# A change to a kernel

A Trainium2 kernel in Tile. Each change is traced through the code before it is run; then its result is given, and at the end why.

## The inputs

From the reference program:

~~~python
kernel_name = 'mk_adj_preln_d4_adj_256_7b1ac9'
~~~

The reference program's inputs, by name, type and shape:

~~~text
x: float32 [128, 128, 256]
adj: float32 [128, 128]
L0_gnn_edge_bias: float32 [128, 256]
L0_gnn_gate_weight: float32 [256, 1]
L0_gnn_bias_gate: float32 [128, 1]
L0_gnn_out_edge_bias: float32 [128, 256]
L0_gnn_out_gate_weight: float32 [256, 1]
L0_gnn_out_bias_gate: float32 [128, 1]
L0_gnn_loop_gate: float32 [256, 1]
L1_gnn_Wqkv: float32 [256, 768]
L1_gnn_Wo: float32 [256, 256]
L2_gnn_W1: float32 [256, 512]
L2_gnn_W2: float32 [512, 1024]
L2_gnn_W3: float32 [1024, 256]
L3_gnn_W1: float32 [512, 256]
L3_gnn_b1: float32 [512]
L3_gnn_g1: float32 [512]
L3_gnn_be1: float32 [512]
L3_gnn_W2: float32 [256, 512]
L3_gnn_b2: float32 [256]
L3_gnn_g2: float32 [256]
L3_gnn_be2: float32 [256]
~~~

## The kernel

This version passes the check below.

~~~python
from contextlib import ExitStack
import concourse.bass as bass
import concourse.tile as tile
from concourse import mybir
from concourse.masks import make_identity
from concourse._compat import with_exitstack
FP = mybir.dt.float32
AF = mybir.ActivationFunctionType
ALU = mybir.AluOpType
AX = mybir.AxisListType
PSUM = bass.MemoryType.PSUM
DRAM = bass.MemoryType.DRAM
P = 128
LN_EPS = 1e-5
BN_EPS = 1e-5
NEG = -1e30
@with_exitstack
def kernel_body(
    ctx: ExitStack,
    tc: tile.TileContext,
    x: bass.AP,
    adj: bass.AP,
    edge_bias: bass.AP,
    gate_weight: bass.AP,
    bias_gate: bass.AP,
    out_edge_bias: bass.AP,
    out_gate_weight: bass.AP,
    out_bias_gate: bass.AP,
    loop_gate: bass.AP,
    Wqkv: bass.AP,
    Wo: bass.AP,
    W1: bass.AP,
    W2: bass.AP,
    W3: bass.AP,
    bW1: bass.AP,
    b1: bass.AP,
    g1: bass.AP,
    be1: bass.AP,
    bW2: bass.AP,
    b2: bass.AP,
    g2: bass.AP,
    be2: bass.AP,
    out: bass.AP,
):
    nc = tc.nc
    B, N, D = x.shape
    G = 4
    NG = B // G
    T = G * N
    DC = D // P
    H1 = W1.shape[1]
    HC1 = H1 // P
    H2 = W2.shape[1]
    HC2 = H2 // P
    F1 = bW1.shape[0]
    FC = F1 // P
    assert N == P and T == 512 and D == 256 and H1 == 512 and B % G == 0
    const = ctx.enter_context(tc.tile_pool(name="const", bufs=1))
    scratch = ctx.enter_context(tc.tile_pool(name="scratch", bufs=1, space=DRAM))
    psum = ctx.enter_context(tc.tile_pool(name="psum", bufs=8, space=PSUM))
    def bank(shape, name):
        return psum.tile(shape, FP, tag="bank", name=name)
    def rows(w):
        return w.rearrange("(c p) f -> p c f", p=P)
    ident = const.tile([P, P], FP, name="ident")
    make_identity(nc, ident)
    adj_sb = const.tile([P, P], FP, name="adj_sb")
    nc.sync.dma_start(adj_sb, adj)
    zs = ExitStack()
    zp = zs.enter_context(tc.tile_pool(name="zp", bufs=2, side="right"))
    ZT = {}
    passA = ExitStack()
    weights = passA.enter_context(tc.tile_pool(name="weights", bufs=1))
    xin = passA.enter_context(tc.tile_pool(name="xin", bufs=4))
    X = {}
    def load_x(g):
        X[g] = xin.tile([P, G, D], FP, tag="x", name=f"x_{g}")
        nc.sync.dma_start(X[g], x[g * G : (g + 1) * G].rearrange("b n d -> n b d"))
    load_x(0)
    w1 = weights.tile([P, DC, H1], FP, name="w1")
    w2 = weights.tile([P, HC1, H2], FP, name="w2")
    w3 = weights.tile([P, HC2, D], FP, name="w3")
    eb = weights.tile([P, D], FP, name="eb")
    oeb = weights.tile([P, D], FP, name="oeb")
    gw = weights.tile([P, 3, D], FP, name="gw")
    gb = const.tile([P, 3], FP, name="gb")
    nhalf = const.tile([P, 8], FP, name="nhalf")
    adjT = const.tile([P, P], FP, name="adjT")
    ain = const.tile([P, P], FP, name="ain")
    aout = const.tile([P, P], FP, name="aout")
    maskb = const.tile([P, P], FP, name="maskb")
    a2T = const.tile([P, P], FP, name="a2T")
    ahT = const.tile([P, P], FP, name="ahT")
    m_qk = weights.tile([P, DC, D], FP, name="m_qk")
    w_vo = weights.tile([P, DC, D], FP, name="w_vo")
    bw1T = weights.tile([P, DC, F1], FP, name="bw1T")
    NV = 3 * FC + 3 * DC
    vecs = const.tile([P, NV], FP, name="vecs")
    stats1 = const.tile([P, FC, NG, 6], FP, name="stats1")
    stats2 = const.tile([P, DC, NG, 6], FP, name="stats2")
    nc.gpsimd.memset(nhalf, -0.5)
    nc.gpsimd.memset(gb, 0.0)
    for i, v in enumerate((gate_weight, out_gate_weight, loop_gate)):
        nc.scalar.dma_start(
            gw[:, i, :], bass.AP(tensor=v.tensor, offset=v.offset, ap=[[0, P], [1, D]])
        )
    nc.scalar.dma_start(gb[:, 0:1], bias_gate)
    nc.scalar.dma_start(gb[:, 1:2], out_bias_gate)
    w = passA.enter_context(tc.tile_pool(name="work", bufs=2))
    small = passA.enter_context(tc.tile_pool(name="small", bufs=4))
    wide1 = w.tile([P, HC2 * T], FP, tag="h2T", name="wide1", bufs=1)
    wide2 = w.tile([P, 3 * HC2 * T // 4], FP, tag="h2s", name="wide2", bufs=1)
    taken = {}
    def part_of(tile_, *shape):
        n = 1
        for k in shape:
            n *= k
        at = taken.get(id(tile_), 0)
        taken[id(tile_)] = at + n
        flat = tile_[:, at : at + n]
        return flat.rearrange("p (a b) -> p a b", a=shape[0]) if len(shape) == 2 else flat
    wqkv, wT = part_of(wide2, DC, 3 * D), part_of(wide2, 3 * DC, D)
    wo = part_of(wide1, DC, D)
    bw1, bw2, bw2t = part_of(wide1, FC, D), part_of(wide1, DC, F1), part_of(wide1, FC, D)
    an, anT, dscr, f = (part_of(wide1, P) for _ in range(4))
    pos = dscr
    vrow = small.tile([NV, P], FP, name="vrow", bufs=1)
    deg = small.tile([P, 4], FP, name="deg", bufs=1)
    dinv = small.tile([P, 1], FP, name="dinv", bufs=1)
    nc.sync.dma_start(wqkv, rows(Wqkv))
    nc.sync.dma_start(wo, rows(Wo))
    nc.sync.dma_start(eb, edge_bias)
    nc.sync.dma_start(oeb, out_edge_bias)
    load_x(1)
    nc.sync.dma_start(w1, rows(W1))
    nc.sync.dma_start(w2, rows(W2))
    load_x(2)
    nc.sync.dma_start(w3, rows(W3))
    nc.sync.dma_start(bw1, rows(bW1))
    nc.sync.dma_start(bw2, rows(bW2))
    at = 0
    for v in (b1, g1, be1, b2, g2, be2):
        k = v.shape[0] // P
        nc.sync.dma_start(vrow[at : at + k, :], v.rearrange("(c p) -> c p", p=P))
        at += k
    def inv_sqrt(dst, src, eps):
        if eps:
            nc.vector.tensor_scalar(dst, src, eps, None, ALU.add)
            src = dst
        nc.gpsimd.tensor_tensor(dst, src, nhalf[:, : dst.shape[1]], ALU.pow)
    BW2T = scratch.tile([P, FC, D], FP, name="BW2T")
    def turned(dst, src, nr, name):
        ncol = src.shape[-1] // P
        for c in range(ncol):
            pt = bank([P, nr, P], f"{name}_{c}")
            for r in range(nr):
                nc.tensor.transpose(pt[:, r, :], src[:, r, c * P : (c + 1) * P], ident)
            nc.scalar.copy(dst[:, c, :].rearrange("p (r q) -> p r q", r=nr), pt)
    pa = bank([P, P], "pa")
    nc.tensor.transpose(pa, adj_sb, ident)
    nc.vector.tensor_copy(adjT, pa)
    for dst, src in ((ain, adj_sb), (aout, adjT)):
        nc.vector.tensor_scalar(pos, src, 0.0, None, ALU.is_gt)
        nc.vector.scalar_tensor_tensor(f, src, 0.0, pos, ALU.min, ALU.add)
        nc.vector.tensor_tensor(dst, f, adj_sb, ALU.mult)
    SETS = {}
    def prepare():
        turned(wT, wqkv, DC, "wqkvT")
        for dst, l0, right, name in (
            (m_qk, 0, wT[:, DC : 2 * DC, :], "pqk"),
            (w_vo, 2 * DC, wo, "pvo"),
        ):
            for i in range(DC):
                pw = bank([P, D], f"{name}_{i}")
                for j in range(DC):
                    nc.tensor.matmul(
                        pw, wT[:, l0 + j, i * P : (i + 1) * P], right[:, j, :],
                        start=(j == 0), stop=(j == DC - 1),
                    )
                nc.scalar.copy(dst[:, i, :], pw)
        yield
        nc.gpsimd.affine_select(
            out=maskb, in_=adj_sb, compare_op=ALU.is_ge, fill=NEG, base=0,
            pattern=[[-1, P]], channel_multiplier=1,
        )
        SETS["q"], SETS["v"] = seven_of(m_qk, "m_qk"), seven_of(w_vo, "w_vo")
        yield
        nc.vector.tensor_tensor(a2T, adjT, adjT, ALU.mult)
        SETS["1"] = seven_of(w1, "w1")
        yield
        SETS["2"] = seven_of(w2, "w2")
        SETS["3"] = seven_of(w3, "w3")
        yield
        turned(bw1T, bw1, FC, "bw1T")
        turned(bw2t, bw2, DC, "bw2T")
        nc.sync.dma_start(BW2T, bw2t)
        yield
        nc.vector.tensor_tensor(an, adj_sb, ident, ALU.add)
        nc.vector.tensor_tensor(anT, adjT, ident, ALU.add)
        nc.vector.tensor_reduce(deg[:, 0:1], anT, AX.X, ALU.add)
        nc.vector.tensor_reduce(deg[:, 1:2], an, AX.X, ALU.add)
        nc.vector.scalar_tensor_tensor(
            dscr, an, 1.0, ident, ALU.mult, ALU.mult, accum_out=deg[:, 2:3]
        )
        nc.vector.tensor_tensor(deg[:, 3:4], deg[:, 0:1], deg[:, 1:2], ALU.add)
        nc.vector.tensor_tensor(deg[:, 3:4], deg[:, 3:4], deg[:, 2:3], ALU.subtract)
        inv_sqrt(dinv, deg[:, 3:4], 0.0)
        nc.vector.tensor_scalar(an, an, dinv, None, ALU.mult)
        ph = bank([P, P], "ph")
        nc.tensor.transpose(ph, an, ident)
        nc.vector.tensor_scalar(ahT, ph, dinv, None, ALU.mult)
        pv = bank([P, NV], "pv")
        nc.tensor.transpose(pv, vrow, ident[:NV, :NV])
        nc.vector.tensor_copy(vecs, pv)
        yield
        SETS["b"] = seven_of(bw1T, "bw1T")
    o1 = 3 * FC
    b1_c, g1_c, be1_c = (vecs[:, i * FC : (i + 1) * FC] for i in range(3))
    b2_c, g2_c, be2_c = (vecs[:, o1 + i * DC : o1 + (i + 1) * DC] for i in range(3))
    LAST = NG - 1
    Z = [scratch.tile([P, FC, T], FP, name=f"z_{g}") for g in range(NG)]
    X3 = [scratch.tile([P, G, D], FP, name=f"x3_{g}") for g in range(NG)]
    def norm(g, layer):
        xt = X[g]
        st = small.tile([P, G, 6], FP, tag="st", name=f"st{layer}_{g}")
        mv = small.tile([P, G, 2], FP, tag="mv", name=f"mv{layer}_{g}")
        for b in range(G):
            nc.vector.bn_stats(st[:, b, :], xt[:, b, :])
        for b in range(G):
            nc.vector.bn_aggr(mv[:, b, :], st[:, b, :])
        rs = small.tile([P, G], FP, tag="rs", name=f"rs{layer}_{g}")
        inv_sqrt(rs, mv[:, :, 1], LN_EPS)
        sh = small.tile([P, G], FP, tag="sh", name=f"sh{layer}_{g}")
        nc.vector.scalar_tensor_tensor(sh, mv[:, :, 0], -1.0, rs, ALU.mult, ALU.mult)
        h = w.tile([P, G, D], FP, tag="h", name=f"h{layer}_{g}", bufs=3)
        for b in range(G):
            nc.scalar.activation(
                h[:, b, :], xt[:, b, :], AF.Relu, bias=sh[:, b : b + 1], scale=rs[:, b : b + 1]
            )
        return h
    def mixed(dst, src, aT, name):
        for c in range(src.shape[-1] // P):
            pm = bank([P, G, P], f"{name}_{c}")
            for b in range(G):
                nc.tensor.matmul(
                    pm[:, b, :], src[:, b, c * P : (c + 1) * P], aT, start=True, stop=True
                )
            nc.vector.tensor_copy(dst[:, c, :], pm.rearrange("p b n -> p (b n)"))
    def quarters(a):
        k, t = a.shape[1] // 2, a.shape[2] // 2
        return a[:, :k, :t], a[:, k:, :t], a[:, :k, t:], a[:, k:, t:]
    def seven_of(b, name):
        b11, b21, b12, b22 = quarters(b)
        extra = weights.tile([P, 3, b.shape[1] // 2, b.shape[2] // 2], FP, name=f"{name}_s")
        t1, t2, t4n = (extra[:, i] for i in range(3))
        nc.gpsimd.tensor_tensor(t1, b12, b11, ALU.subtract)
        nc.gpsimd.tensor_tensor(t2, b22, t1, ALU.subtract)
        nc.gpsimd.tensor_tensor(t4n, b21, t2, ALU.subtract)
        nc.gpsimd.tensor_tensor(b12, b22, b12, ALU.subtract)
        return b11, b21, b22, t4n, t1, t2, b12
    def sums(engine, a, extra, s3=None):
        a11, a12, a21, a22 = a
        s3 = a21 if s3 is None else s3
        s1, s2, s4 = (extra[:, i] for i in range(3))
        engine.tensor_tensor(s1, a21, a22, ALU.add)
        engine.tensor_tensor(s2, s1, a11, ALU.subtract)
        engine.tensor_tensor(s4, a12, s2, ALU.subtract)
        engine.tensor_tensor(s3, a11, a21, ALU.subtract)
        return a11, a12, s4, a22, s1, s2, s3
    def quarters_t(aT):
        return quarters(aT)
    def rows_by_half(a_r, b_r, wide):
        def product(r, pb, first):
            nk = a_r[r].shape[1]
            for rr in range(2):
                for c in range(nk):
                    nc.tensor.matmul(
                        pb[:, rr, :], a_r[r][:, c, rr * P : (rr + 1) * P], b_r[r][:, c, :wide],
                        start=(first and rr == 0 and c == 0), stop=(c == nk - 1),
                        skip_group_check=True,
                    )
        return product
    def columns_by_half(a_r, b_r, j0):
        def product(r, pb, first):
            nk = a_r[r].shape[1]
            for jj in range(2):
                at = (j0 + jj) * P
                for c in range(nk):
                    nc.tensor.matmul(
                        pb[:, jj, :], b_r[r][:, c, at : at + P], a_r[r][:, c, :],
                        start=(first and jj == 0 and c == 0), stop=(c == nk - 1),
                        skip_group_check=True,
                    )
        return product
    def seven(product, put, shape, name):
        def kept(pb, i):
            t = w.tile(shape, FP, tag="kept", name=f"{name}_t{i}", bufs=6)
            nc.scalar.copy(t, pb)
            return t
        px = bank(shape, f"{name}_x")
        product(0, px, True)
        t1 = kept(px, 1)
        yield
        py = bank(shape, f"{name}_y")
        product(1, py, True)
        put((0, 0), py, t1)
        yield
        pz = bank(shape, f"{name}_z")
        product(4, pz, True)
        t5 = kept(pz, 5)
        yield
        product(5, px, False)
        t2 = kept(px, 2)
        yield
        product(2, pz, False)
        put((0, 1), pz, t2)
        yield
        product(6, px, False)
        put((1, 1), px, t5)
        yield
        product(3, px, False)
        put((1, 0), px, None)
        yield
    def layer0(g):
        xt = X[g]
        h = norm(g, 0)
        yield
        gl = small.tile([P, G, 3], FP, tag="gl", name=f"gl_{g}")
        gs = w.tile([P, D], FP, tag="gs", name=f"gs_{g}", bufs=1)
        for b in range(G):
            for i in range(3):
                nc.vector.scalar_tensor_tensor(
                    gs, h[:, b, :], 1.0, gw[:, i, :], ALU.mult, ALU.mult,
                    accum_out=gl[:, b, i : i + 1],
                )
            if b == 1:
                yield
        nc.vector.tensor_tensor(gl, gl, gb[:, None, :].to_broadcast([P, G, 3]), ALU.add)
        gt = small.tile([P, G, 3], FP, tag="gt", name=f"gt_{g}")
        nc.scalar.activation(gt, gl, AF.Sigmoid)
        yield
        um = w.tile([P, 2, G, D], FP, tag="um", name=f"m_{g}", bufs=1)
        bias = um[:, 0]
        cmb, cmbT = (
            um[:, 1, 2 * k : 2 * k + 2, :].rearrange("p a (b n) -> p (a b) n", n=P) for k in range(2)
        )
        for b in range(G):
            nc.scalar.activation(bias[:, b, :], eb, AF.Copy, scale=gt[:, b, 0:1])
            nc.scalar.activation(cmb[:, b, :], ain, AF.Copy, scale=gt[:, b, 0:1])
            nc.vector.scalar_tensor_tensor(
                cmb[:, b, :], aout, gt[:, b, 1:2], cmb[:, b, :], ALU.mult, ALU.add
            )
            nc.vector.scalar_tensor_tensor(
                cmb[:, b, :], ident, gt[:, b, 2:3], cmb[:, b, :], ALU.mult, ALU.add
            )
        yield
        for b in range(G):
            nc.vector.scalar_tensor_tensor(
                bias[:, b, :], oeb, gt[:, b, 1:2], bias[:, b, :], ALU.mult, ALU.add
            )
        pc = bank([P, G, P], f"pc_{g}")
        for b in range(G):
            nc.tensor.transpose(pc[:, b, :], cmb[:, b, :], ident)
        nc.vector.tensor_copy(cmbT, pc)
        yield
        for q in range(G // 2):
            pm = bank([P, 2, D], f"pm_{g}_{q}")
            for r in range(2):
                b = 2 * q + r
                nc.tensor.matmul(pm[:, r, :], cmbT[:, b, :], h[:, b, :], start=True, stop=True)
            half = slice(2 * q, 2 * q + 2)
            nc.vector.tensor_tensor(bias[:, half, :], pm, bias[:, half, :], ALU.add)
        yield
        nc.vector.scalar_tensor_tensor(xt, bias, 0.0, xt, ALU.max, ALU.add)
        yield
    def layer1(g):
        xt = X[g]
        h = norm(g, 1)
        yield
        hT = w.tile([P, DC, T], FP, tag="dT", name=f"hT_{g}", bufs=2)
        for c in range(DC):
            pt = bank([P, G, P], f"pt_{g}_{c}")
            for b in range(G):
                nc.tensor.transpose(pt[:, b, :], h[:, b, c * P : (c + 1) * P], ident)
            nc.scalar.copy(hT[:, c, :], pt.rearrange("p b n -> p (b n)"))
        ex = w.tile([P, 4, 1, T // 2], FP, tag="ex", name=f"hs_{g}", bufs=2)
        hs = sums(nc.vector, quarters_t(hT), ex, ex[:, 3])
        yield
        qv = w.tile([P, 2, DC, 2, D], FP, tag="qv", name=f"qv_{g}", bufs=1)
        def product(r, pb, first):
            nc.tensor.matmul(
                pb[:, 0, :], SETS["q"][r][:, 0, :], hs[r][:, 0, :],
                start=first, stop=True, skip_group_check=True,
            )
            for rr in range(2):
                nc.tensor.matmul(
                    pb[:, 1, rr * P : (rr + 1) * P], hs[r][:, 0, rr * P : (rr + 1) * P],
                    SETS["v"][r][:, 0, :], start=False, stop=True, skip_group_check=True,
                )
        def put(ij, pb, other):
            dst = qv[:, ij[0], ij[1]]
            if other is None:
                nc.scalar.copy(dst, pb)
            else:
                nc.vector.tensor_tensor(dst, pb, other, ALU.add)
        yield from seven(product, put, [P, 2, D], f"pqv_{g}")
        def v_of(b):
            return qv[:, b // 2, :, 1, (b % 2) * P : (b % 2 + 1) * P]
        ps = bank([P, G, P], f"ps_{g}")
        for b in range(G):
            for c in range(DC):
                nc.tensor.matmul(
                    ps[:, b, :], qv[:, b // 2, c, 0, (b % 2) * P : (b % 2 + 1) * P],
                    hT[:, c, b * P : (b + 1) * P],
                    start=(c == 0), stop=(c == DC - 1),
                )
        p = w.tile([P, G, P], FP, tag="p", name=f"p_{g}", bufs=1)
        nc.vector.scalar_tensor_tensor(
            p, ps, 1.0 / D**0.5, maskb[:, None, :].to_broadcast([P, G, P]), ALU.mult, ALU.add
        )
        nmax = small.tile([P, G], FP, tag="nmax", name=f"nmax_{g}")
        nc.vector.tensor_reduce(nmax, p, AX.X, ALU.max, negate=True)
        psumr = small.tile([P, G], FP, tag="psumr", name=f"psumr_{g}")
        for b in range(G):
            nc.scalar.activation(
                p[:, b, :], p[:, b, :], AF.Exp, bias=nmax[:, b : b + 1],
                accum_out=psumr[:, b : b + 1],
            )
        rsum = small.tile([P, G], FP, tag="rsum", name=f"rsum_{g}")
        nc.vector.reciprocal(rsum, psumr)
        yield
        pp = bank([P, G, P], f"pp_{g}")
        for b in range(G):
            nc.tensor.transpose(pp[:, b, :], p[:, b, :], ident)
        pT = w.tile([P, G, P], FP, tag="pT", name=f"pT_{g}", bufs=1)
        nc.vector.tensor_copy(pT, pp)
        yield
        for q in range(G // 2):
            py = bank([P, 2, D], f"py_{g}_{q}")
            for r in range(2):
                b = 2 * q + r
                nc.tensor.matmul(py[:, r, :], pT[:, b, :], v_of(b), start=True, stop=True)
            for r in range(2):
                b = 2 * q + r
                nc.vector.scalar_tensor_tensor(
                    xt[:, b, :], py[:, r, :], rsum[:, b : b + 1], xt[:, b, :], ALU.mult, ALU.add
                )
        yield
        h = norm(g, 2)
        yield
        mT = w.tile([P, DC, T], FP, tag="dT", name=f"mT_{g}", bufs=2)
        mixed(mT, h, a2T, f"pm2_{g}")
        ex = w.tile([P, 3, 1, T // 2], FP, tag="ex", name=f"ms_{g}", bufs=2)
        ms = sums(nc.vector, quarters_t(mT), ex)
        yield
        u = w.tile([P, G, H1], FP, tag="um", name=f"u_{g}", bufs=1)
        def put(ij, pb, other):
            i, j = ij
            dst = u[:, 2 * i : 2 * i + 2, j * H1 // 2 : (j + 1) * H1 // 2]
            if other is None:
                nc.scalar.activation(dst, pb, AF.Relu)
            else:
                nc.vector.tensor_tensor(dst, pb, other, ALU.add)
                nc.scalar.activation(dst, dst, AF.Relu)
        yield from seven(
            rows_by_half(ms, SETS["1"], H1 // 2), put, [P, 2, H1 // 2], f"pu_{g}"
        )
        uT = w.tile([P, HC1, T], FP, tag="uT", name=f"uT_{g}", bufs=1)
        mixed(uT, u, a2T, f"pmu_{g}")
        ex = w.tile([P, 3, HC1 // 2, T // 2], FP, tag="us", name=f"us_{g}", bufs=1)
        US[g] = sums(nc.vector, quarters_t(uT), ex)
        yield
    def layer2(g):
        xt, us = X[g], US[g]
        h2T = w.tile([P, HC2, T], FP, tag="h2T", name=f"h2T_{g}", bufs=1)
        a11, a12, a21, a22 = quarters_t(h2T)
        ex = w.tile([P, 3, HC2 // 2, T // 2], FP, tag="h2s", name=f"h2s_{g}", bufs=1)
        h2s = (a11, a12, ex[:, 2], a22, ex[:, 0], ex[:, 1], a21)
        def wide(q):
            def put(ij, pb, other):
                i, j = ij
                j = j * HC2 // 2 + 2 * q
                dst = h2T[:, j : j + 2, i * T // 2 : (i + 1) * T // 2]
                if other is None:
                    nc.scalar.activation(dst, pb, AF.Relu)
                    mine = slice(2 * q, 2 * q + 2)
                    sums(
                        nc.vector if q else nc.gpsimd,
                        [a[:, mine] for a in (a11, a12, a21, a22)], ex[:, :, mine],
                    )
                else:
                    nc.vector.tensor_tensor(dst, pb, other, ALU.add)
                    nc.scalar.activation(dst, dst, AF.Relu)
            return seven(
                columns_by_half(us, SETS["2"], 2 * q), put, [P, 2, T // 2], f"p2_{g}_{q}"
            )
        s = w.tile([P, G, D], FP, tag="qv", name=f"s_{g}", bufs=1)
        def put_s(ij, pb, other):
            i, j = ij
            dst = s[:, 2 * i : 2 * i + 2, j * P : (j + 1) * P]
            if other is None:
                nc.scalar.copy(dst, pb)
            else:
                nc.vector.tensor_tensor(dst, pb, other, ALU.add)
        yield from wide(0)
        late = wide(1)
        for _ in range(6):
            yield next(late)
        third = seven(rows_by_half(h2s, SETS["3"], P), put_s, [P, 2, P], f"p3_{g}")
        yield next(third)
        yield from late
        yield from third
        for q in range(G // 2):
            pr = bank([P, 2, D], f"pr_{g}_{q}")
            nc.tensor.matmul(pr, a2T, s[:, 2 * q : 2 * q + 2, :], start=True, stop=True)
            nc.vector.tensor_tensor(
                xt[:, 2 * q : 2 * q + 2, :], pr, xt[:, 2 * q : 2 * q + 2, :], ALU.add
            )
        nc.gpsimd.dma_start(X3[g], xt)
        yield
    def layer3(g):
        h = norm(g, 3)
        yield
        gT = w.tile([P, DC, T], FP, tag="dT", name=f"gT_{g}", bufs=2)
        mixed(gT, h, ahT, f"pg_{g}")
        ex = w.tile([P, 3, 1, T // 2], FP, tag="ex", name=f"gs_{g}", bufs=2)
        gs = sums(nc.gpsimd, quarters_t(gT), ex)
        yield
        z = ZT[g] = [zp.tile([P, 2, T], FP, tag="z", name=f"zo_{g}_{j}") for j in range(2)]
        done = []
        def put(ij, pb, other):
            i, j = ij
            dst = z[j][:, :, i * T // 2 : (i + 1) * T // 2]
            if other is None:
                nc.scalar.copy(dst, pb)
            else:
                nc.vector.tensor_tensor(dst, pb, other, ALU.add)
            done.append(j)
            if done.count(j) == 2:
                for jj in range(2):
                    nc.vector.bn_stats(stats1[:, 2 * j + jj, g, :], z[j][:, jj, :])
                if g != LAST:
                    nc.sync.dma_start(Z[g][:, 2 * j : 2 * j + 2, :], z[j])
        yield from seven(columns_by_half(gs, SETS["b"], 0), put, [P, 2, T // 2], f"pz_{g}")
    TURN = "CCBCABBCDABCBBCABDDCBADCDDBDCDCBACBBCACACCCbBCBBCBCBBCBCBCBd"
    US = {}
    AHEAD = 3
    def part(f, g):
        return f(g) if 0 <= g < NG else iter(())
    FILL = "apaapaaaaBBABBBBBBBpBABBBApBABBpABBpABBABB"
    stream = {"a": layer0(0), "p": prepare(), "B": layer1(0), "A": part(layer0, 1)}
    for k in FILL:
        next(stream[k])
    assert all(next(stream[k], k) == k for k in "aAB")
    bs, ds = part(layer1, 1), stream["p"]
    next(bs)
    for g in range(NG):
        if g + AHEAD < NG:
            load_x(g + AHEAD)
        stream = {
            "A": part(layer0, g + 2), "B": bs, "C": layer2(g), "D": ds,
            "b": part(layer1, g + 2), "d": layer3(g),
        }
        for k in TURN:
            next(stream[k], None)
        assert all(next(stream[k], k) == k for k in "ABCD")
        bs, ds = stream["b"], stream["d"]
    for _ in ds:
        pass
    passA.close()
    def bn_affine(stats, nch, gam, bet, name, bias=None):
        mv = const.tile([P, nch, 2], FP, name=f"mv_{name}")
        for j in range(nch):
            nc.vector.bn_aggr(mv[:, j, :], stats[:, j].rearrange("p g s -> p (g s)"))
        mean = mv[:, :, 0]
        if bias is not None:
            mean = const.tile([P, nch], FP, name=f"mean_{name}")
            nc.vector.tensor_tensor(mean, mv[:, :, 0], bias, ALU.add)
        sc = const.tile([P, nch], FP, name=f"sc_{name}")
        inv_sqrt(sc, mv[:, :, 1], BN_EPS)
        nc.vector.tensor_tensor(sc, sc, gam, ALU.mult)
        sh = const.tile([P, nch], FP, name=f"sh_{name}")
        nc.vector.tensor_tensor(sh, mean, sc, ALU.mult)
        nc.vector.tensor_tensor(sh, bet, sh, ALU.subtract)
        if bias is not None:
            part = const.tile([P, nch], FP, name=f"part_{name}")
            nc.vector.tensor_tensor(part, bias, sc, ALU.mult)
            nc.vector.tensor_tensor(sh, sh, part, ALU.add)
        return sc, sh
    keep = ctx.enter_context(tc.tile_pool(name="keep", bufs=1, reuse_waits="tile"))
    O = [keep.tile([P, DC, T], FP, name=f"o_{g}") for g in range(NG)]
    EARLY = 6
    x3p = ctx.enter_context(tc.tile_pool(name="x3p", bufs=EARLY, reuse_waits="tile"))
    zin = zs.enter_context(
        tc.tile_pool(name="zin", bufs=3, side="right", reuse_waits="tile")
    )
    bw2T = keep.tile([P, FC, D], FP, name="bw2T")
    nc.scalar.dma_start(bw2T, BW2T)
    ORDER = [LAST, *range(LAST)]
    AT_ONCE = 3
    R = {}
    def load_z(n):
        z = zin.tile([P, FC, T], FP, tag="zi", name=f"zi_{ORDER[n]}")
        nc.sync.dma_start(z, Z[ORDER[n]])
        ZT[ORDER[n]] = [z[:, j, :] for j in range(FC)]
    def load_x3(g, pool, tag):
        R[g] = pool.tile([P, G, D], FP, tag=tag, name=f"x3i_{g}")
        nc.gpsimd.dma_start(R[g], X3[g])
    for n in range(1, 1 + AT_ONCE):
        load_z(n)
    sc1, sh1 = bn_affine(stats1, FC, g1_c, be1_c, "bn1", b1_c)
    ZT[LAST] = [z[:, jj, :] for z in ZT[LAST] for jj in range(2)]
    for n, g in enumerate(ORDER):
        z = ZT[g]
        for j in range(FC):
            nc.scalar.activation(
                z[j], z[j], AF.Relu,
                bias=sh1[:, j : j + 1], scale=sc1[:, j : j + 1],
            )
        for i in range(DC):
            po = bank([P, T], f"po_{g}_{i}")
            for j in range(FC):
                nc.tensor.matmul(
                    po, bw2T[:, j, i * P : (i + 1) * P], z[j],
                    start=(j == 0), stop=(j == FC - 1),
                )
            nc.vector.tensor_scalar(O[g][:, i, :], po, b2_c[:, i : i + 1], None, ALU.add)
            nc.vector.bn_stats(stats2[:, i, g, :], O[g][:, i, :])
        if n + 1 + AT_ONCE < NG:
            load_z(n + 1 + AT_ONCE)
        if n % 4 == 3 and n // 4 < EARLY:
            load_x3(n // 4, x3p, "x3")
    zs.close()
    late = ctx.enter_context(tc.tile_pool(name="late", bufs=9, reuse_waits="tile"))
    def load_later(g):
        load_x3(g, *((late, "x3l") if EARLY <= g < EARLY + 9 or g % 5 > 1 else (x3p, "x3")))
    for g in range(EARLY, EARLY + 9):
        load_later(g)
    sc2, sh2 = bn_affine(stats2, DC, g2_c, be2_c, "bn2")
    for g in range(NG):
        x3 = R[g]
        for i in range(DC):
            nc.scalar.activation(
                O[g][:, i, :], O[g][:, i, :], AF.Identity,
                bias=sh2[:, i : i + 1], scale=sc2[:, i : i + 1],
            )
        for q in range(G // 2):
            pt = bank([P, 2, D], f"pto_{g}_{q}")
            for r in range(2):
                b = 2 * q + r
                for i in range(DC):
                    nc.tensor.transpose(
                        pt[:, r, i * P : (i + 1) * P], O[g][:, i, b * P : (b + 1) * P], ident
                    )
            half = slice(2 * q, 2 * q + 2)
            nc.vector.tensor_tensor(x3[:, half, :], pt, x3[:, half, :], ALU.add)
            at = g * G + 2 * q
            nc.sync.dma_start(out[at : at + 2].rearrange("b n d -> n b d"), x3[:, half, :])
        if g + EARLY + 9 < NG:
            load_later(g + EARLY + 9)
_INS = [
    "x", "adj", "L0_gnn_edge_bias", "L0_gnn_gate_weight", "L0_gnn_bias_gate",
    "L0_gnn_out_edge_bias", "L0_gnn_out_gate_weight", "L0_gnn_out_bias_gate",
    "L0_gnn_loop_gate", "L1_gnn_Wqkv", "L1_gnn_Wo", "L2_gnn_W1", "L2_gnn_W2",
    "L2_gnn_W3", "L3_gnn_W1", "L3_gnn_b1", "L3_gnn_g1", "L3_gnn_be1", "L3_gnn_W2",
    "L3_gnn_b2", "L3_gnn_g2", "L3_gnn_be2",
]
_OUTS = [((128, 128, 256), "float32")]
def kernel(**inputs):
    import numpy as _np
    import concourse.bacc as _bacc
    import concourse.tile as _tile
    from concourse import mybir as _mybir
    from concourse.bass_utils import run_bass_kernel_spmd as _run
    nc = _bacc.Bacc("TRN2", target_bir_lowering=False, num_devices=1)
    arrays, args = {}, []
    for name in _INS:
        a = _np.ascontiguousarray(inputs[name])
        arrays[f"in_{name}_dram"] = a
        args.append(nc.dram_tensor(f"in_{name}_dram", a.shape, _mybir.dt.from_np(a.dtype), kind="ExternalInput").ap())
    for i, (shape, dtype) in enumerate(_OUTS):
        dt = _mybir.dt.from_np(_np.dtype(dtype))
        args.append(nc.dram_tensor(f"out_{i}_dram", shape, dt, kind="ExternalOutput").ap())
    with _tile.TileContext(nc) as tc:
        kernel_body(tc, *args)
    r = _run(nc, [arrays], core_ids=[0])
    got = tuple(r.results[0][f"out_{i}_dram"] for i in range(len(_OUTS)))
    return got[0]
~~~

## The check

Each version is built for the chip and then run in the instruction-level simulator with its race detector on. The run must end, and the outputs must be finite and agree with the reference within bounds. A version can fail by a data race, a semaphore race, a deadlock, NaN or inf, wrong values, a read of memory that it has not written, or a refusal by the build. The simulator fills memory that was never written with NaN and refuses most reads of bytes that still belong to an earlier tile. Tile gives a tile its slot at its first write; tiles of one tag take their slots in the order in which the code first writes them, while other ready work may be reordered; a deadlock over slots is found when the kernel is built.

## Change 1, to the kernel above

~~~diff
--- before.py
+++ after.py
@@ -148,7 +148,26 @@
             nc.vector.tensor_scalar(dst, src, eps, None, ALU.add)
             src = dst
         nc.gpsimd.tensor_tensor(dst, src, nhalf[:, : dst.shape[1]], ALU.pow)
+    def quarters(a):
+        k, t = a.shape[1] // 2, a.shape[2] // 2
+        return a[:, :k, :t], a[:, k:, :t], a[:, :k, t:], a[:, k:, t:]
+    def set_of(b, extra):
+        b11, b21, b12, b22 = quarters(b)
+        return b11, b21, b22, extra[:, 2], extra[:, 0], extra[:, 1], b12
+    def seven_of(b, name, extra=None):
+        b11, b21, b12, b22 = quarters(b)
+        if extra is None:
+            extra = weights.tile([P, 3, b.shape[1] // 2, b.shape[2] // 2], FP, name=f"{name}_s")
+        operands = set_of(b, extra)
+        t4n, t1, t2 = operands[3:6]
+        nc.gpsimd.tensor_tensor(t1, b12, b11, ALU.subtract)
+        nc.gpsimd.tensor_tensor(t2, b22, t1, ALU.subtract)
+        nc.gpsimd.tensor_tensor(t4n, b21, t2, ALU.subtract)
+        nc.gpsimd.tensor_tensor(b12, b22, b12, ALU.subtract)
+        return operands
     BW2T = scratch.tile([P, FC, D], FP, name="BW2T")
+    BW2S = scratch.tile([P, 3, FC // 2, D // 2], FP, name="BW2S")
+    bw2s = bw1[:, :3, :].rearrange("p a (b c) -> p a b c", b=FC // 2)
     def turned(dst, src, nr, name):
         ncol = src.shape[-1] // P
         for c in range(ncol):
@@ -193,6 +212,8 @@
         yield
         turned(bw1T, bw1, FC, "bw1T")
         turned(bw2t, bw2, DC, "bw2T")
+        seven_of(bw2t, "bw2t", bw2s)
+        nc.sync.dma_start(BW2S, bw2s)
         nc.sync.dma_start(BW2T, bw2t)
         yield
         nc.vector.tensor_tensor(an, adj_sb, ident, ALU.add)
@@ -229,35 +250,25 @@
         for b in range(G):
             nc.vector.bn_aggr(mv[:, b, :], st[:, b, :])
         rs = small.tile([P, G], FP, tag="rs", name=f"rs{layer}_{g}")
-        inv_sqrt(rs, mv[:, :, 1], LN_EPS)
+        nc.gpsimd.tensor_scalar(rs, mv[:, :, 1], LN_EPS, None, ALU.add)
+        nc.gpsimd.tensor_tensor(rs, rs, nhalf[:, :G], ALU.pow)
         sh = small.tile([P, G], FP, tag="sh", name=f"sh{layer}_{g}")
-        nc.vector.scalar_tensor_tensor(sh, mv[:, :, 0], -1.0, rs, ALU.mult, ALU.mult)
+        nc.gpsimd.tensor_scalar(sh, mv[:, :, 0], -1.0, None, ALU.mult)
+        nc.gpsimd.tensor_tensor(sh, sh, rs, ALU.mult)
         h = w.tile([P, G, D], FP, tag="h", name=f"h{layer}_{g}", bufs=3)
         for b in range(G):
             nc.scalar.activation(
                 h[:, b, :], xt[:, b, :], AF.Relu, bias=sh[:, b : b + 1], scale=rs[:, b : b + 1]
             )
         return h
-    def mixed(dst, src, aT, name):
+    def mixed(dst, src, aT, name, evict):
         for c in range(src.shape[-1] // P):
             pm = bank([P, G, P], f"{name}_{c}")
             for b in range(G):
                 nc.tensor.matmul(
                     pm[:, b, :], src[:, b, c * P : (c + 1) * P], aT, start=True, stop=True
                 )
-            nc.vector.tensor_copy(dst[:, c, :], pm.rearrange("p b n -> p (b n)"))
-    def quarters(a):
-        k, t = a.shape[1] // 2, a.shape[2] // 2
-        return a[:, :k, :t], a[:, k:, :t], a[:, :k, t:], a[:, k:, t:]
-    def seven_of(b, name):
-        b11, b21, b12, b22 = quarters(b)
-        extra = weights.tile([P, 3, b.shape[1] // 2, b.shape[2] // 2], FP, name=f"{name}_s")
-        t1, t2, t4n = (extra[:, i] for i in range(3))
-        nc.gpsimd.tensor_tensor(t1, b12, b11, ALU.subtract)
-        nc.gpsimd.tensor_tensor(t2, b22, t1, ALU.subtract)
-        nc.gpsimd.tensor_tensor(t4n, b21, t2, ALU.subtract)
-        nc.gpsimd.tensor_tensor(b12, b22, b12, ALU.subtract)
-        return b11, b21, b22, t4n, t1, t2, b12
+            evict(dst[:, c, :], pm.rearrange("p b n -> p (b n)"))
     def sums(engine, a, extra, s3=None):
         a11, a12, a21, a22 = a
         s3 = a21 if s3 is None else s3
@@ -292,9 +303,9 @@
                         skip_group_check=True,
                     )
         return product
-    def seven(product, put, shape, name):
+    def seven(product, put, shape, name, pool=None):
         def kept(pb, i):
-            t = w.tile(shape, FP, tag="kept", name=f"{name}_t{i}", bufs=6)
+            t = (pool or w).tile(shape, FP, tag="kept", name=f"{name}_t{i}", bufs=6)
             nc.scalar.copy(t, pb)
             return t
         px = bank(shape, f"{name}_x")
@@ -382,7 +393,8 @@
             pt = bank([P, G, P], f"pt_{g}_{c}")
             for b in range(G):
                 nc.tensor.transpose(pt[:, b, :], h[:, b, c * P : (c + 1) * P], ident)
-            nc.scalar.copy(hT[:, c, :], pt.rearrange("p b n -> p (b n)"))
+            evict = nc.vector.tensor_copy if c else nc.scalar.copy
+            evict(hT[:, c, :], pt.rearrange("p b n -> p (b n)"))
         ex = w.tile([P, 4, 1, T // 2], FP, tag="ex", name=f"hs_{g}", bufs=2)
         hs = sums(nc.vector, quarters_t(hT), ex, ex[:, 3])
         yield
@@ -449,7 +461,7 @@
         h = norm(g, 2)
         yield
         mT = w.tile([P, DC, T], FP, tag="dT", name=f"mT_{g}", bufs=2)
-        mixed(mT, h, a2T, f"pm2_{g}")
+        mixed(mT, h, a2T, f"pm2_{g}", nc.scalar.copy)
         ex = w.tile([P, 3, 1, T // 2], FP, tag="ex", name=f"ms_{g}", bufs=2)
         ms = sums(nc.vector, quarters_t(mT), ex)
         yield
@@ -466,7 +478,7 @@
             rows_by_half(ms, SETS["1"], H1 // 2), put, [P, 2, H1 // 2], f"pu_{g}"
         )
         uT = w.tile([P, HC1, T], FP, tag="uT", name=f"uT_{g}", bufs=1)
-        mixed(uT, u, a2T, f"pmu_{g}")
+        mixed(uT, u, a2T, f"pmu_{g}", nc.vector.tensor_copy)
         ex = w.tile([P, 3, HC1 // 2, T // 2], FP, tag="us", name=f"us_{g}", bufs=1)
         US[g] = sums(nc.vector, quarters_t(uT), ex)
         yield
@@ -485,7 +497,7 @@
                     nc.scalar.activation(dst, pb, AF.Relu)
                     mine = slice(2 * q, 2 * q + 2)
                     sums(
-                        nc.vector if q else nc.gpsimd,
+                        nc.vector,
                         [a[:, mine] for a in (a11, a12, a21, a22)], ex[:, :, mine],
                     )
                 else:
@@ -522,9 +534,9 @@
         h = norm(g, 3)
         yield
         gT = w.tile([P, DC, T], FP, tag="dT", name=f"gT_{g}", bufs=2)
-        mixed(gT, h, ahT, f"pg_{g}")
+        mixed(gT, h, ahT, f"pg_{g}", nc.vector.tensor_copy)
         ex = w.tile([P, 3, 1, T // 2], FP, tag="ex", name=f"gs_{g}", bufs=2)
-        gs = sums(nc.gpsimd, quarters_t(gT), ex)
+        gs = sums(nc.vector, quarters_t(gT), ex)
         yield
         z = ZT[g] = [zp.tile([P, 2, T], FP, tag="z", name=f"zo_{g}_{j}") for j in range(2)]
         done = []
@@ -547,26 +559,27 @@
     AHEAD = 3
     def part(f, g):
         return f(g) if 0 <= g < NG else iter(())
-    FILL = "apaapaaaaBBABBBBBBBpBABBBApBABBpABBpABBABB"
-    stream = {"a": layer0(0), "p": prepare(), "B": layer1(0), "A": part(layer0, 1)}
-    for k in FILL:
-        next(stream[k])
-    assert all(next(stream[k], k) == k for k in "aAB")
-    bs, ds = part(layer1, 1), stream["p"]
-    next(bs)
-    for g in range(NG):
-        if g + AHEAD < NG:
-            load_x(g + AHEAD)
-        stream = {
-            "A": part(layer0, g + 2), "B": bs, "C": layer2(g), "D": ds,
-            "b": part(layer1, g + 2), "d": layer3(g),
-        }
-        for k in TURN:
-            next(stream[k], None)
-        assert all(next(stream[k], k) == k for k in "ABCD")
-        bs, ds = stream["b"], stream["d"]
-    for _ in ds:
-        pass
+    with tc.manual_schedule(engines={mybir.EngineType.PE, mybir.EngineType.DVE}):
+        FILL = "apaapaaaaBBABBBBBBBpBABBBApBABBpABBpABBABB"
+        stream = {"a": layer0(0), "p": prepare(), "B": layer1(0), "A": part(layer0, 1)}
+        for k in FILL:
+            next(stream[k])
+        assert all(next(stream[k], k) == k for k in "aAB")
+        bs, ds = part(layer1, 1), stream["p"]
+        next(bs)
+        for g in range(NG):
+            if g + AHEAD < NG:
+                load_x(g + AHEAD)
+            stream = {
+                "A": part(layer0, g + 2), "B": bs, "C": layer2(g), "D": ds,
+                "b": part(layer1, g + 2), "d": layer3(g),
+            }
+            for k in TURN:
+                next(stream[k], None)
+            assert all(next(stream[k], k) == k for k in "ABCD")
+            bs, ds = stream["b"], stream["d"]
+        for _ in ds:
+            pass
     passA.close()
     def bn_affine(stats, nch, gam, bet, name, bias=None):
         mv = const.tile([P, nch, 2], FP, name=f"mv_{name}")
@@ -589,54 +602,90 @@
         return sc, sh
     keep = ctx.enter_context(tc.tile_pool(name="keep", bufs=1, reuse_waits="tile"))
     O = [keep.tile([P, DC, T], FP, name=f"o_{g}") for g in range(NG)]
-    EARLY = 6
+    EARLY, LATE = 4, 11
     x3p = ctx.enter_context(tc.tile_pool(name="x3p", bufs=EARLY, reuse_waits="tile"))
     zin = zs.enter_context(
         tc.tile_pool(name="zin", bufs=3, side="right", reuse_waits="tile")
     )
+    zw = zs.enter_context(tc.tile_pool(name="zw", bufs=2, side="right", reuse_waits="tile"))
     bw2T = keep.tile([P, FC, D], FP, name="bw2T")
     nc.scalar.dma_start(bw2T, BW2T)
+    bw2s = keep.tile([P, 3, FC // 2, D // 2], FP, name="bw2s_late")
+    nc.scalar.dma_start(bw2s, BW2S)
+    BW2R = set_of(bw2T, bw2s)
     ORDER = [LAST, *range(LAST)]
     AT_ONCE = 3
     R = {}
     def load_z(n):
         z = zin.tile([P, FC, T], FP, tag="zi", name=f"zi_{ORDER[n]}")
         nc.sync.dma_start(z, Z[ORDER[n]])
-        ZT[ORDER[n]] = [z[:, j, :] for j in range(FC)]
+        ZT[ORDER[n]] = [z[:, :FC // 2, :], z[:, FC // 2 :, :]]
     def load_x3(g, pool, tag):
         R[g] = pool.tile([P, G, D], FP, tag=tag, name=f"x3i_{g}")
         nc.gpsimd.dma_start(R[g], X3[g])
+    def second(g):
+        zl, zr = ZT[g]
+        ex = zw.tile([P, 2, FC // 2, T // 2], FP, tag="zs", name=f"zs_{g}")
+        a11, a21, a12, a22 = (z[:, :, i * T // 2 : (i + 1) * T // 2] for z in (zl, zr) for i in range(2))
+        s1, s2 = ex[:, 0], ex[:, 1]
+        a_r = a11, a12, a12, a22, s1, s2, a21
+        for j in range(FC):
+            z = ZT[g][j // 2][:, j % 2, :]
+            nc.scalar.activation(
+                z, z, AF.Relu, bias=sh1[:, j : j + 1], scale=sc1[:, j : j + 1],
+            )
+            yield
+        nc.vector.tensor_tensor(s1, a21, a22, ALU.add)
+        nc.vector.tensor_tensor(a21, a11, a21, ALU.subtract)
+        nc.vector.tensor_tensor(s2, s1, a11, ALU.subtract)
+        yield
+        def product(r, pb, first):
+            for c in range(FC // 2):
+                nc.tensor.matmul(
+                    pb, BW2R[r][:, c, :], a_r[r][:, c, :],
+                    start=(first and c == 0), stop=(c == FC // 2 - 1), skip_group_check=True,
+                )
+            if r == 1:
+                nc.vector.tensor_tensor(a12, a12, s2, ALU.subtract)
+        done = []
+        def put(ij, pb, other):
+            i, j = ij
+            dst = O[g][:, j, i * T // 2 : (i + 1) * T // 2]
+            if other is None:
+                nc.scalar.copy(dst, pb)
+            else:
+                nc.vector.tensor_tensor(dst, pb, other, ALU.add)
+            done.append(j)
+            if done.count(j) == 2:
+                nc.vector.bn_stats(stats2[:, j, g, :], O[g][:, j, :])
+        yield from seven(product, put, [P, T // 2], f"po_{g}", zw)
     for n in range(1, 1 + AT_ONCE):
         load_z(n)
     sc1, sh1 = bn_affine(stats1, FC, g1_c, be1_c, "bn1", b1_c)
-    ZT[LAST] = [z[:, jj, :] for z in ZT[LAST] for jj in range(2)]
+    PREPARE = FC + 1
+    now = second(LAST)
+    for _ in range(PREPARE + 1):
+        next(now)
     for n, g in enumerate(ORDER):
-        z = ZT[g]
-        for j in range(FC):
-            nc.scalar.activation(
-                z[j], z[j], AF.Relu,
-                bias=sh1[:, j : j + 1], scale=sc1[:, j : j + 1],
-            )
-        for i in range(DC):
-            po = bank([P, T], f"po_{g}_{i}")
-            for j in range(FC):
-                nc.tensor.matmul(
-                    po, bw2T[:, j, i * P : (i + 1) * P], z[j],
-                    start=(j == 0), stop=(j == FC - 1),
-                )
-            nc.vector.tensor_scalar(O[g][:, i, :], po, b2_c[:, i : i + 1], None, ALU.add)
-            nc.vector.bn_stats(stats2[:, i, g, :], O[g][:, i, :])
+        then = second(ORDER[n + 1]) if n + 1 < NG else iter(())
+        for _ in range(PREPARE):
+            next(now)
+            next(then, None)
+        next(then, None)
+        for _ in now:
+            pass
+        now = then
         if n + 1 + AT_ONCE < NG:
             load_z(n + 1 + AT_ONCE)
         if n % 4 == 3 and n // 4 < EARLY:
             load_x3(n // 4, x3p, "x3")
     zs.close()
-    late = ctx.enter_context(tc.tile_pool(name="late", bufs=9, reuse_waits="tile"))
+    late = ctx.enter_context(tc.tile_pool(name="late", bufs=LATE, reuse_waits="tile"))
     def load_later(g):
-        load_x3(g, *((late, "x3l") if EARLY <= g < EARLY + 9 or g % 5 > 1 else (x3p, "x3")))
-    for g in range(EARLY, EARLY + 9):
+        load_x3(g, *((x3p, "x3") if g % (EARLY + LATE) < EARLY else (late, "x3l")))
+    for g in range(EARLY, EARLY + LATE):
         load_later(g)
-    sc2, sh2 = bn_affine(stats2, DC, g2_c, be2_c, "bn2")
+    sc2, sh2 = bn_affine(stats2, DC, g2_c, be2_c, "bn2", b2_c)
     for g in range(NG):
         x3 = R[g]
         for i in range(DC):
@@ -656,8 +705,8 @@
             nc.vector.tensor_tensor(x3[:, half, :], pt, x3[:, half, :], ALU.add)
             at = g * G + 2 * q
             nc.sync.dma_start(out[at : at + 2].rearrange("b n d -> n b d"), x3[:, half, :])
-        if g + EARLY + 9 < NG:
-            load_later(g + EARLY + 9)
+        if g + EARLY + LATE < NG:
+            load_later(g + EARLY + LATE)
 _INS = [
     "x", "adj", "L0_gnn_edge_bias", "L0_gnn_gate_weight", "L0_gnn_bias_gate",
     "L0_gnn_out_edge_bias", "L0_gnn_out_gate_weight", "L0_gnn_out_bias_gate",
~~~

### Trace

1. The diff in order, without judgement.
   - `quarters` and `seven_of` move up, `set_of` is new, and `seven_of` takes an optional `extra`.
   - `BW2S` is a new DRAM tile. `bw2s` is a view of `bw1[:, :3, :]` inside `wide1`.
   - `prepare` stage 5 adds `seven_of(bw2t, "bw2t", bw2s)` and a store.
   - `norm`: `rs` and `sh` move to GpSimd.
   - `mixed` gets an `evict` argument, `seven` gets a `pool`, and several copies and sums change engine.
   - The FILL and TURN section goes under `tc.manual_schedule(engines={PE, DVE})`, with both strings unchanged.
   - The late phase gets `zw`, `second`, a late `bw2s`, `EARLY, LATE = 4, 11`, and `bn_affine(..., b2_c)`.

2. `bw2s`: `bw1` is [P, 4, 256], so the view is [P, 3, 2, 128]. The quarters of `bw2t` [P, 4, 256] are [P, 2, 128], so shapes agree. Are the bytes of `bw1` still needed? `turned(bw1T, bw1, FC, "bw1T")` reads them just above, and the tracked tile orders the GpSimd writes after those transposes. The later `bw2s = keep.tile(...)` rebinds the closure name, but the fifth `p` of FILL has already used the old one. `BW2T` is stored after b12 is rewritten, as `set_of(bw2T, bw2s)` expects.

3. `norm`: `mv`, `rs`, `sh` and `nhalf` are SBUF tiles, so the rule that GpSimd cannot touch PSUM is respected. The value (var+eps)^-0.5 and -mean*rs are unchanged. The `evict` engines are ScalarE and VectorE, and both read PSUM.

4. `manual_schedule` names PE and DVE: on those engines the code order becomes the issue order. Question: does the code order ever put the first write of a tile on DVE before the last access to the tile whose slot it needs? Earlier that was harmless, since ready work could be moved ahead. The interleaving strings must be walked by tag.

5. Segments per generator.
   - layer0: A1 norm, A2 and A3 gates, A4 first writes `um` (`m_g`), A5 and A6 use it, A7 last reads it (`bias`). Seven yields.
   - layer1: B1 norm, B2 `hT`, B3 to B9 `seven` for `qv`, B10 softmax, B11 `pT`, B12 `xt`, B13 norm, B14 `mT`, B15 to B21 `seven` for `u`, B22 `uT`.
   - In B15 only `t1` is kept. In B16 `put((0, 0), py, t1)` makes the first write of `u`: `nc.vector.tensor_tensor(dst, pb, other, ALU.add)`, on DVE.
   - layer2: C1 to C22, `s` on tag `qv` from C16. layer3: D1 to D9.

6. Steady state, TURN, positions in the string.
   - Tag `um`, `bufs=1`: `m` from A4 (22) to A7 (40), `u` from B16 (48) to B22 (59). Disjoint.
   - Tag `qv`: `qv` from B4 (7) to B12 (35), `s` from C16 (43) to C22 (58). Disjoint.
   - `uT`: last read C15 (42); `us`: last read C12 (37); next write of both B22 (59).
   - `dT` and `ex`, two slots each: hT 3–27 and gT 9–30, then mT 45–57; hs 3–21 and gs 9–30, then ms. At most two live.
   - `h`, three slots: at most two live at once.
   TURN closes on every tag checked, in every trip, since positions are the same for each g.

7. Fill phase: `FILL = "apaapaaaaBBABBBBBBBpBABBBApBABBpABBpABBABB"`, positions from 1.
   - a4 to a7 are at 6 to 9, so `m_0` is released after 9.
   - B1, B2 at 10, 11; B3 to B9 at 13 to 19; B10 at 21; B11 to B13 at 23 to 25; B14 at 28; B15 at 30; B16 at 31; B22 at 42.
   - A1 at 12, A2 at 22, A3 at 26, A4 at 29, A5 at 33, A6 at 37, A7 at 40.
   So `m_1` is first written at 29 and lives until 40, while `u_0` is first written at 31.

8. Both come from tag `um`: `um = w.tile([P, 2, G, D], FP, tag="um", name=f"m_{g}", bufs=1)` and `u = w.tile([P, G, H1], FP, tag="um", name=f"u_{g}", bufs=1)`. There is one slot. `m_1` is written first (position 29) and takes it. At 31 the DVE add into `u_0` needs the slot, so it waits for the release of `m_1`.
   That release depends on all accessors of `m_1`: at 33 the DVE `scalar_tensor_tensor` with `oeb` and the `cmbT` copy, at 37 the add of `pm`, at 40 `nc.vector.scalar_tensor_tensor(xt, bias, 0.0, xt, ALU.max, ALU.add)`. All are on DVE, behind position 31. DVE in code order cannot reach them.

9. Could something break the cycle? Another slot: no, `bufs=1` on both. Another engine for the add at 31: no, `nc.vector`. Could `u_0` take the slot before `m_1`? Tiles of one tag are first written in code order, and A4 precedes B16; besides, A4's own DVE adds to `cmb` stand ahead at 29. The passing version escaped because A5 to A7 on DVE could go ahead of the waiting add.

10. Late phase, briefly. `second`: s1, then a21 becomes a11-a21, then s2; a12 becomes a12-s2 after product 1 has read it, and product 2 then reads s4. The operand pairing with `set_of` agrees. `bn_affine` with `b2_c` gives bet - (mean+b)sc + b·sc, so the omitted bias cancels correctly.
    Space per partition: const about 9184, `keep` 131072+4096+3072, `x3p` 16384, right side 8192+24576+8192+6144; total 210912 against 212992. It fits by about 2 KiB, small tables permitting. After `zs.close()`, `late` takes 45056, less than the 47104 freed.

11. Weighing: the values, aliasing and space close. The remaining fault is the cycle in FILL between the `u_0` write and the `m_1` reads on DVE, certain if the named engines keep code order, which is what the manager's name and engine set indicate. It lies in the first stretch of scheduling. The forecast is a deadlock over the `um` slot, found when the kernel is built.

Verdict before the run: it deadlocks (chance of passing: 7 in 100).

### Result

The version deadlocked.

~~~text
DeadlockException: Deadlock detected!
Tile x_4_1201 (needed by I-1202, InstDMACopy from kernel.py::78) is waiting for a slot of tag 'x' of pool 'xin' (bufs=4); all of that tag's slots are held by x_0_79, x_1_123, x_2_127, x_3_713.
Tile u_0_563 (needed by I-572, InstTensorTensor from kernel.py::475) is waiting for a slot of tag 'um' of pool 'work' (bufs=1); all of that tag's slots are held by m_1_546.
If the tiles on a line above must be live at the same time, raise bufs= for their tag or give some of them another tag.
  line 733, in kernel: with _tile.TileContext(nc) as tc:
~~~

## Trying a fix

Step 8 found this fault: u_0, needed by I-572, waits for the one slot of 'um', which m_1 holds. The x_4 line follows from it, since x_0 stays in use. The repair must finish segment A7 before B16 in FILL; extra slots would cost space.

~~~diff
--- before.py
+++ after.py
@@ -561,5 +561,5 @@
         return f(g) if 0 <= g < NG else iter(())
     with tc.manual_schedule(engines={mybir.EngineType.PE, mybir.EngineType.DVE}):
-        FILL = "apaapaaaaBBABBBBBBBpBABBBApBABBpABBpABBABB"
+        FILL = "apaapaaaaBBABBABBABBBpABABABBApBBBpBBpBBBB"
         stream = {"a": layer0(0), "p": prepare(), "B": layer1(0), "A": part(layer0, 1)}
         for k in FILL:
~~~

The counts stay 7 a, 6 p, 22 B and 7 A. Now m_1 lives from position 23 to 30 and u_0 from 34 to 42. SETS["1"] comes at 22, before B15 at 33, and h needs at most two slots. In TURN the tags kept and bank need at most 6 and 8 slots. The risk left is a hidden fault in the late phase, whose space margin is about 2 KiB. Chance of passing: 85 in 100.

The patched version passed the check.

The run confirms that reordering `FILL` removes the cycle and that no other fault stops the check; the patched version was not run on a chip. The patch cures the fault for the check and keeps `tc.manual_schedule`. It gives up the old interleaving of `B16` to `B22` with `A5` to `A7`. "The repair must finish segment A7 before B16" is too strong: starting `A4` after `B22` would also separate the tiles.

## Why change 1 failed

The rule comes from the check's text: a tile takes its slot at its first write, and tiles of one tag are first written in code order. The runs bear out that `tc.manual_schedule` also holds the named engines to code order. In the passing kernel the later DVE work on the tile that held the slot could go ahead of the waiting add, and that freedom protected the same `FILL`.

On a chip. The build stops while the instructions are being ordered, so no program exists and nothing reaches a chip.

The trace in hindsight. Steps 7 to 9 decided it; the `FILL` positions 29, 31, 33, 37 and 40 recount correctly.

Step 8 is false in "depends on all accessors of `m_1` … All are on DVE": the PE transposes of `cmb` at 33 and the PE matmuls from `cmbT` at 37 also read it. The DVE ones still close the cycle.

Step 6 is false in "hs 3–21 and gs 9–30" for tag `ex`: the last `ex` read of `hs` is product 6 at 17, and that of `gs` is product 2 at 26, since without `s3` its product 6 at 28 reads `a21` in `gT`. Positions 21 and 30 read only `a22`, in `hT` and `gT`.

That the manager keeps code order was inferred from its name; the results support it. The patched version keeps `TURN` and the late phase unchanged and passes, which settles step 6's conclusion that `TURN` closes and step 10's tight space.

To carry over. When a change pins an engine to code order, walk each shared tag with its `bufs=` through the interleaving, including the start-up string. Where a new tile needs a slot that is still held, no work on the pinned engine that the release of that slot needs, directly or through another engine, may stand behind the new tile's first write or behind work that waits for that write.
